# A change to a kernel

A Trainium2 kernel in raw Bass. Each change is traced through the code before it is run; then its result is given, and at the end why.

## The inputs

The reference program's inputs, by name, type and shape:

~~~text
x: float32 [16, 128, 256]
ctx_1024: float32 [16, 128, 256]
fside_BxS2_0: float32 [16, 128]
mask_Bx1xSxS2_bk1: bool [16, 1, 128, 128]
mask_BxS2xS_ik0: int32 [16, 128, 128]
mask_BxS2_ff1: float32 [16, 128]
L0_attn_ln1_w: float32 [256]
L0_attn_ln2_w: float32 [256]
L0_attn_time_decay: float32 [256]
L0_attn_time_first: float32 [256]
L0_attn_time_mix_k: float32 [256]
L0_attn_time_mix_v: float32 [256]
L0_attn_time_mix_r: float32 [256]
L0_attn_W_key: float32 [256, 256]
L0_attn_W_value: float32 [256, 256]
L0_attn_W_recept: float32 [256, 256]
L0_attn_W_out: float32 [256, 256]
L0_attn_time_mix_k2: float32 [256]
L0_attn_time_mix_r2: float32 [256]
L0_attn_W_key2: float32 [256, 1024]
L0_attn_W_value2: float32 [1024, 256]
L0_attn_W_recept2: float32 [256, 256]
L0_xattn_Wq: float32 [256, 256]
L0_xattn_bq: float32 [256]
L0_xattn_Wk: float32 [256, 256]
L0_xattn_bk: float32 [256]
L0_xattn_Wv: float32 [256, 256]
L0_xattn_bv: float32 [256]
L0_xattn_Wo: float32 [256, 256]
L0_xattn_bo: float32 [256]
L0_ffn_W_fc: float32 [1024, 256]
L0_ffn_ln_w: float32 [1024]
L0_ffn_ln_b: float32 [1024]
L0_ffn_W_proj: float32 [256, 1024]
L1_attn_W_attn: float32 [256, 768]
L1_attn_b_attn: float32 [768]
L1_attn_W_proj: float32 [256, 256]
L1_attn_b_proj: float32 [256]
L1_xattn_w_qk: float32 [256, 512]
L1_xattn_b_qk: float32 [512]
L1_xattn_w_value: float32 [256, 256]
L1_xattn_b_value: float32 [256]
L1_xattn_w_off: float32 [256, 128]
L1_xattn_b_off: float32 [128]
L1_xattn_w_attw: float32 [256, 64]
L1_xattn_b_attw: float32 [64]
L1_xattn_w_out: float32 [256, 256]
L1_xattn_b_out: float32 [256]
L1_ffn_router_w: float32 [256, 8]
L1_ffn_router_b: float32 [8]
L1_ffn_routed_w1: float32 [8, 256, 128]
L1_ffn_routed_w3: float32 [8, 256, 128]
L1_ffn_routed_w2: float32 [8, 128, 256]
L1_ffn_shared_w1: float32 [2, 256, 128]
L1_ffn_shared_w3: float32 [2, 256, 128]
L1_ffn_shared_w2: float32 [2, 128, 256]
L2_attn_Wq: float32 [16, 256, 64]
L2_attn_Wk: float32 [16, 256, 64]
L2_attn_Wv: float32 [16, 256, 64]
L2_attn_Wo: float32 [16, 64, 256]
L2_attn_bq: float32 [16, 64]
L2_attn_bk: float32 [16, 64]
L2_attn_bv: float32 [16, 64]
L2_attn_bo: float32 [256]
L2_xattn_ln_w: float32 [256]
L2_xattn_ln_b: float32 [256]
L2_xattn_Wq: float32 [256, 512]
L2_xattn_Wkv: float32 [256, 1024]
L2_xattn_Wout: float32 [512, 256]
L2_ffn_ln1_g: float32 [256]
L2_ffn_ln1_b: float32 [256]
L2_ffn_ln2_g: float32 [256]
L2_ffn_ln2_b: float32 [256]
L2_ffn_wq: float32 [256, 256]
L2_ffn_bq: float32 [256]
L2_ffn_wk: float32 [256, 256]
L2_ffn_bk: float32 [256]
L2_ffn_wv: float32 [256, 256]
L2_ffn_bv: float32 [256]
L2_ffn_wo: float32 [256, 256]
L2_ffn_bo: float32 [256]
L2_ffn_gate_w: float32 [256, 8]
L2_ffn_gate_b: float32 [8]
L2_ffn_w1: float32 [8, 256, 1024]
L2_ffn_b1: float32 [8, 1024]
L2_ffn_w2: float32 [8, 1024, 256]
L2_ffn_b2: float32 [8, 256]
L3_attn_Wv: float32 [256, 512]
L3_attn_bv: float32 [512]
L3_attn_Wg: float32 [256, 512]
L3_attn_bg: float32 [512]
L3_attn_Win: float32 [256, 128]
L3_attn_bin_: float32 [128]
L3_attn_Wout: float32 [512, 256]
L3_attn_bout: float32 [256]
L3_attn_g_qq: float32 [128]
L3_attn_b_qq: float32 [128]
L3_attn_g_qk: float32 [128]
L3_attn_b_qk: float32 [128]
L3_attn_g_lq: float32 [128]
L3_attn_b_lq: float32 [128]
L3_attn_g_lk: float32 [128]
L3_attn_b_lk: float32 [128]
L3_xattn_Wq: float32 [256, 256]
L3_xattn_Wk: float32 [256, 64]
L3_xattn_Wv: float32 [256, 64]
L3_xattn_Wo: float32 [256, 256]
L3_xattn_time_bias_weight: float32 []
L3_ffn_rw1: float32 [256, 1024]
L3_ffn_rb1: float32 [1024]
L3_ffn_rw2: float32 [1024, 8]
L3_ffn_rb2: float32 [8]
L3_ffn_W1: float32 [8, 256, 1024]
L3_ffn_b1: float32 [8, 1024]
L3_ffn_W2: float32 [8, 1024, 256]
L3_ffn_b2: float32 [8, 256]
~~~

## The kernel

This version passes the check below. Parts that the changes do not touch are left out, as marked.

~~~python
import math
import concourse.bass as bass
from concourse import mybir
from contextlib import ExitStack
F32 = mybir.dt.float32
U8 = mybir.dt.uint8
BF16 = mybir.dt.bfloat16
I32 = mybir.dt.int32
ALU = mybir.AluOpType
ACT = mybir.ActivationFunctionType
AX = mybir.AxisListType
P = 128
NB = 16
D = 256
KC = D // P
GR = 4
NG = NB // GR
TG = GR * P
ARENA = 8192
VECS = 2560
LEAD = 3
NE = 8
# ... lines 23 to 29 stand in the diff
def done(n):
    return n + (1 + LEAD)
class Chip:
    def __init__(self, nc, ins, out, ctx):
        self.nc, self.ins, self.out, self.ctx = nc, ins, out, ctx
        self.block_sems = []
        self.X = self.sb("X", [P, NB, D])
# ... lines 37 to 51 left out
        self.pidx = self.sb("pidx", [P, 1])
# ... lines 53 to 55 left out
        self.iota = self.sb("iota", [P, IOTA])
        self.iota_i = self.sb("iota_i", [P, IOTA], I32)
        self.sorted_rows = nc.dram_tensor("sorted_rows", (NE * NB * P, ROW), F32, kind="Internal").ap()
        self.results = nc.dram_tensor("results", ((2 * NB + MAX_TILES) * P, D), F32, kind="Internal").ap()
        self.rows_zeroed = self.lasting_sem("rows_zeroed")
# ... lines 61 to 63 left out
        self.bn = self.sb("bn", [P, NB, 6])
        self.mv = self.sb("mv", [P, NB, 2])
# ... lines 66 to 75 left out
        for part in self.spare:
# ... lines 77 to 90 left out
    def sem(self, name):
        self.block_sems.append(self.nc.alloc_semaphore(name=name))
        return self.block_sems[-1]
# ... lines 94 to 101 left out
        self.chip, self.side = chip, side
        self.loaded = chip.lasting_sem(f"{tag}_weights_loaded")
        self.at = {True: 0, False: 0}
# ... lines 105 to 110 left out
        self.at[big] = o + n
# ... lines 112 to 158 left out
def ln_stats_vector(chip, dve, src, s, twice=False, eps=LN_EPS, second_eps=LN_EPS, have=None, part=slice(0, NB)):
# ... lines 160 to 169 left out
    dve.tensor_scalar(chip.var[:, part], chip.mv[:, part, 1], eps, None, ALU.add).then_inc(s["var_ready"], 1)
# ... lines 171 to 173 left out
    if twice:
# ... lines 175 to 178 left out
        dve.tensor_scalar(chip.var[:, part], chip.rstd2[:, part], second_eps, None, ALU.add).then_inc(s["var_ready"], 1)
# ... lines 180 to 184 left out
def ln_stats_scalar(chip, act, s, twice=False, have=None, part=slice(0, NB)):
    if have == "rstd":
        return
    for n in range(2 if twice else 1):
        act.wait_ge(s["var_ready"], n + 1)
        act.activation(chip.std[:, part], chip.var[:, part], ACT.Sqrt).then_inc(s["std_ready"], 1)
class Head:
    def __init__(self, chip, tag, rows):
        self.chip, self.rows = chip, rows
        self.stats = {n: chip.sem(f"{tag}_head_{n}") for n in ("var_ready", "std_ready")}
        self.rows_ready, self.turned = chip.sem(f"{tag}_head_rows_ready"), chip.sem(f"{tag}_head_turned")
        self.part = slice(0, GR)
    def make_rows(self, dve, src):
        chip = self.chip
        ln_stats_vector(chip, dve, src, self.stats, chip.head_twice, have="mv", part=self.part)
# ... lines 200 to 204 left out
        ln_stats_scalar(self.chip, act, self.stats, self.chip.head_twice, part=self.part)
# ... lines 206 to 227 left out
def setup_block(chip, first):
# ... lines 229 to 232 left out
    with nc.Block() as block:
        @block.gpsimd
        def _(pool):
# ... lines 236 to 241 left out
            pool.iota(chip.iota_i[:, :], pattern=[[1, IOTA]], base=0, channel_multiplier=0).then_inc(iota_ready, 1)
            pool.iota(chip.pidx_i[:, :], pattern=[[1, 1]], base=0, channel_multiplier=1).then_inc(iota_ready, 1)
# ... lines 244 to 275 left out
        def _(sp):
# ... lines 277 to 280 left out
            sp.dma_start(chip.sorted_rows.rearrange("(t p) d -> p t d", p=P),
                         chip.zeros[:, :].unsqueeze(1).to_broadcast([P, NE * NB, ROW])).then_inc(chip.rows_zeroed, 16)
# ... lines 283 to 296 left out
PAIR = 2
PT = PAIR * P
# ... lines 299 to 301 left out
def attention_block(chip, plan, w, prefetch, have_stats, leave_twice):
# ... lines 303 to 307 left out
    CS = C // S
# ... lines 309 to 330 left out
    at, number = {}, {}
# ... lines 332 to 356 left out
    with ExitStack() as scope:
        sb = lambda n, s, d=F32: chip.block_sb(f"{t_}_{n}", s, d, scope)
        sem = lambda n: chip.sem(f"{t_}_{n}")
        yn = sb("yn", [P, PAIR, D])
# ... lines 361 to 381 left out
        own = chip.block_of[16]
# ... lines 383 to 430 left out
        ct_ready, wide_ready, gap_ready, log_ready = sem("ct_ready"), sem("wide_ready"), sem("gap_ready"), sem("log_ready")
# ... lines 432 to 449 left out
        with nc.Block() as block:
# ... lines 451 to 476 left out
            def _(pe):
# ... lines 478 to 527 left out
                def score(t):
# ... lines 529 to 544 left out
                    if small:
                        for half in range(2):
                            for a in range(2):
                                rows, cols = slice(64 * a, 64 * a + 64), slice(half * PT, half * PT + PT)
# ... lines 549 to 552 left out
                    else:
                        for h in range(HEADS):
                            c, rows = st * CS + h // 2, slice(64 * (h % 2), 64 * (h % 2) + 64)
# ... lines 556 to 627 left out
            def _(dve):
# ... lines 629 to 643 left out
                def make_valid(g):
# ... lines 645 to 651 left out
                    else:
# ... lines 653 to 655 left out
                        dve.tensor_scalar(valid[:, :, :], raw[:, g % 2, :, :], 0.0, None, ALU.not_equal).then_inc(valid_ready, 1)
                def empty(x):
# ... lines 658 to 700 left out
                    elif kind == "t":
# ... lines 702 to 705 left out
                        dve.sem_inc(gap_ready, 1)
# ... lines 707 to 741 left out
                for t in range(T + VALUES + 2):
# ... lines 743 to 755 left out
                    if 0 <= t - 1 < T:
# ... lines 757 to 764 left out
                        dve.reciprocal(rinv[:, u % (TURN + 1), :], rsum[:, u % 2, :]).then_inc(rinv_ready, 1)
# ... lines 766 to 784 left out
            def _(pool):
                w.wait(pool)
                rows = chip.X if plan.residual == "X" else chip.Y
# ... lines 788 to 796 left out
                def next_rows(g):
# ... lines 798 to 800 left out
                    normalise(g, yn[:, :, :], scale).then_inc(yn_ready, 1)
# ... lines 802 to 831 left out
            def _(act):
# ... lines 833 to 879 left out
                if plan.mask == "timebias":
                    for n in range(NB // 4):
                        act.wait_ge(gap_ready, n + 1)
# ... lines 883 to 894 left out
                for t in range(T + VALUES + 2):
# ... lines 896 to 900 left out
                    if t < T:
                        exps(t, 1)
                        if plan.mask == "support":
                            act.activation(padt[:, t % 2, :], nmx[:, t % 2, :], ACT.Exp, bias=pad_logit[:, 0:1]).then_inc(pads_done, 1)
# ... lines 905 to 979 left out
    def __init__(self, tag, names, hidden, keep, deep_router=False, from_y=False):
        self.tag, self.names, self.hidden, self.keep = tag, names, hidden, keep
        self.deep_router, self.from_y = deep_router, from_y
def sorted_experts_block(chip, plan, w, prefetch, have_stats):
    nc, t, keep = chip.nc, plan.tag, plan.keep
    side, deep = w.side, plan.deep_router
    F, TOK = plan.hidden, NB * P
    NT = NB * keep + NE - 1
# ... lines 988 to 992 left out
    last = prefetch is None
    flat_y = chip.Y[:, :, :].rearrange("p b d -> p (b d)")
    with ExitStack() as scope:
        chip.spare = [[chip.vecs[side], w.at[False]], [chip.vecs[1 - side], 0]]
        own = lambda n, s, d=F32: chip.block_sb(f"{t}_{n}", s, d, scope)
        sem = lambda n: chip.sem(f"{t}_{n}")
        yn = chip.sb(f"{t}_yn", [P, NB, ROW], F32, scope)
# ... lines 1000 to 1008 left out
        best, best2 = own("best", [P, NB]), own("best2", [P, NB])
# ... lines 1010 to 1012 left out
        place_i = [own(f"place{c}_i", [P, NB], mybir.dt.uint32) for c in range(keep)]
        e, g1 = own("e", [P, NB]), own("g1", [P, NB])
        lower, wide = own("lower", [P, NE, NE]), own("wide", [P, NT, NE])
        count, ntiles, end, begin, cut, shift = [own(n, [P, NE]) for n in ("count", "ntiles", "end", "begin", "cut", "shift")]
        exceeds, thresholds = own("exceeds", [P, NE, NB]), own("thresholds", [P, NB])
# ... lines 1018 to 1030 stand in the diff
        table = chip.sorted_rows
        results = chip.results
        hbank = [chip.ps(f"{t}_hidden{i}", scope) for i in range(2)]
        tbank = [chip.ps(f"{t}_hiddenT{i}", scope) for i in range(2)]
        obank = [chip.ps(f"{t}_out{i}", scope) for i in range(2)]
# ... lines 1036 to 1044 left out
        logits_ready, logits_read = sem("logits_ready"), sem("logits_read")
        hot_ready, ranks_ready, ranks_read = sem("hot_ready"), sem("ranks_ready"), sem("ranks_read")
        places_ready = sem("places_ready")
# ... lines 1048 to 1053 stand in the diff
        h_filled = [sem("h0_filled"), sem("h1_filled")]
# ... lines 1055 to 1068 stand in the diff
                    if n in late:
                        sp.wait_ge(logits_ready, NG)
                    for dst, part in expert_loads(chip, plan, e, side):
                        sp.dma_start(dst, part).then_inc(w.v["landed"], 16)
                def load(n):
# ... lines 1074 to 1076 left out
                    at = sp.value_load(row_at[0:1, n:n + 1], min_val=0, max_val=NE * TOK - P)
                    sp.dma_start(rows[:, n % 2, :], table[bass.ds(at, P), :]).then_inc(rows_in[n % 2], 16)
                sp.wait_ge(owners_ready, 1)
                sp.wait_ge(scattered, 16 * NB * keep)
                for n in range(NT):
# ... lines 1082 to 1099 stand in the diff
                def turn_rows(g):
                    pe.wait_ge(yn_ready, g + 1 - first_turned)
                    for kc in range(KC):
                        if g > first_turned:
                            pe.wait_ge(yT_ready[kc], g - first_turned)
                        for j in range(GR):
                            mm = pe.transpose(obank[kc][:, j * P:(j + 1) * P], yn[:, g * GR + j, kc * P:(kc + 1) * P], chip.ident[:, :])
# ... lines 1107 to 1148 left out
                def rank(g):
# ... lines 1150 to 1152 left out
                    mine = hot[:, g * GR:(g + 1) * GR, :].rearrange("p b e -> p (b e)")
# ... lines 1154 to 1207 left out
                def first_layer(n, at):
                    pe.wait_ge(rowsT_ready, n + 1)
                    for a in range(2):
                        if n:
                            pe.wait_ge(h_copied[a], n)
                        for kc in range(KC):
                            mm = pe.matmul(hbank[a][:, :], rowsT[:, n % 2, kc, :], chip.room[:, bass.ds(at + (kc * F + a * half_f), half_f)],
                                           start=(kc == 0), stop=(kc == KC - 1))
                        mm.then_inc(h_filled[a], 1)
                def turn_hidden(n):
                    for a in range(2):
                        pe.wait_ge(h_copied[a], n + 1)
                        if n:
                            pe.wait_ge(hT_ready[a], n)
                        for q in range(HS):
                            mm = pe.transpose(tbank[a][:, q * P:(q + 1) * P], h[:, a, q * P:(q + 1) * P], chip.ident[:, :])
# ... lines 1224 to 1230 stand in the diff
                        mm = pe.matmul(obank[n % 2][:, 0:D], hT[:, f, :], chip.room[:, bass.ds(at + (SLOT // 2 + f * D), D)],
                                       start=(f == 0), stop=(f == HC - 1))
                    mm.then_inc(out_filled, 1)
# ... lines 1234 to 1256 left out
            def _(dve):
# ... lines 1258 to 1264 left out
                def add_y(g):
                    mine = slice(g * GR, (g + 1) * GR)
# ... lines 1267 to 1281 left out
                def empty_yT(g):
                    dve.wait_ge(y_turned, KC * (g - first_turned) + 1)
                    y_affine(dve, 0, yT[:, 0, g * TG:(g + 1) * TG], obank[0][:, :]).then_inc(yT_ready[0], 1)
# ... lines 1285 to 1294 left out
                    empty_yT(1)
                if deep and first_turned:
                    normalise(0)
# ... lines 1298 to 1311 stand in the diff
                def first_max(g, best, onehot, at):
                    mine = slice(g * GR, (g + 1) * GR)
                    dve.tensor_reduce(best[:, mine], lg[:, mine, :], AX.X, ALU.max)
                    dve.drain()
                    dve.tensor_tensor(hit[:, :, :], lg[:, mine, :], best[:, mine].unsqueeze(2).to_broadcast([P, GR, NE]), ALU.is_equal)
# ... lines 1317 to 1323 left out
                def choose(g):
                    mine = slice(g * GR, (g + 1) * GR)
                    dve.wait_ge(logits_ready, g + 1)
                    dve.tensor_copy(lg[:, mine, :], lbank[:, g * GR * NE:(g + 1) * GR * NE].rearrange("p (b e) -> p b e", b=GR)).then_inc(logits_read, 1)
                    dve.drain()
                    first_max(g, best, one, yn[:, mine, D + 1])
                    if keep == 2:
                        dve.scalar_tensor_tensor(out=lg[:, mine, :], in0=one[:, mine, :], scalar=-1e30, in1=lg[:, mine, :], op0=ALU.mult, op1=ALU.add)
                        dve.drain()
                        first_max(g, best2, two, place_f[:, 0, :])
                        dve.tensor_tensor(hot[:, mine, :], one[:, mine, :], two[:, mine, :], ALU.add)
                    else:
# ... lines 1336 to 1344 stand in the diff
                                      first_row[:, :].unsqueeze(1).to_broadcast([P, GR, NE]), ALU.add).then_inc(ranks_read, 1)
                    dve.drain()
                    for c in range(keep):
                        dve.tensor_tensor(chosen[:, c, :, :], place[:, :, :], (one, two)[c][:, mine, :], ALU.mult)
                    dve.drain()
                    for c in range(keep):
                        dve.tensor_reduce(place_f[:, c, :], chosen[:, c, :, :], AX.X, ALU.add)
                    dve.drain()
                    for c in range(keep):
                        dve.tensor_copy(place_i[c][:, mine], place_f[:, c, :])
# ... lines 1355 to 1427 left out
                dve.scalar_tensor_tensor(out=limit[:, :], in0=chip.iota[:, 0:NT], scalar=-float(P), in1=limit[:, :], op0=ALU.mult, op1=ALU.add)
                dve.tensor_scalar(owner[:, :], owner[:, :], -float(NE), None, ALU.add)
                dve.tensor_scalar(dump[:, :], chip.iota[:, 0:NT], float(P), dump_row[:, 0:1], ALU.mult, ALU.add)
                dve.drain()
                dve.tensor_scalar(real[:, :], limit[:, :], chip.pidx[:, 0:1], None, ALU.is_gt)
                dve.drain()
# ... lines 1434 to 1440 stand in the diff
                    dve.drain()
                    dve.reciprocal(g1[:, :], g1[:, :])
                    dve.drain()
                    dve.tensor_tensor(e[:, :], e[:, :], g1[:, :], ALU.mult)
# ... lines 1445 to 1454 left out
                    dve.wait_ge(h_filled[0], n + 1)
                    dve.tensor_copy(h[:, 0, :], hbank[0][:, :]).then_inc(h_copied[0], 1)
                def aim(n):
# ... lines 1458 to 1464 stand in the diff
                    else:
                        dve.tensor_copy(dest_f[:, par, 1:2], rows[:, par, D:D + 1])
                    dve.drain()
                    dve.scalar_tensor_tensor(out=dest[:, par:par + 1], in0=dest_f[:, par, 1:2], scalar=real[:, n:n + 1], in1=dump[:, n:n + 1], op0=ALU.mult, op1=ALU.add).then_inc(dest_ready, 1)
                def relu(n):
                    at = dve.value_load(bias_at[0:1, n:n + 1], min_val=0, max_val=(NE - 1) * HC)
                    dve.wait_ge(hT_filled[0], n + 1)
                    for q in range(HS):
                        op = dve.tensor_scalar(hT[:, q, :], tbank[0][:, q * P:(q + 1) * P], w.v["b1"][:, bass.ds(at + q, 1)], 0.0, ALU.add, ALU.max)
                    op.then_inc(hT_ready[0], 1)
                def empty_out(n):
                    at = dve.value_load(b2_at[0:1, n:n + 1], min_val=0, max_val=(NE - 1) * D)
# ... lines 1477 to 1483 stand in the diff
                for n in range(NT):
                    if n + 1 < NT:
                        empty_rows(n + 1)
                    relu(n)
                    if n + 1 < NT:
# ... lines 1489 to 1495 stand in the diff
                        op = dve.tensor_tensor(chip.X[:, mine, :], chip.X[:, mine, :], back[0][:, mine, :], ALU.add)
                    else:
                        for c, weight in enumerate((g1, e)):
                            if c:
                                dve.drain()
                            for b in range(g * GR, (g + 1) * GR):
# ... lines 1502 to 1514 stand in the diff
                    squares = chip.mv.rearrange("p (g j) n -> p g j n", j=GR)[:, :, 2:GR, 1]
                    dve.tensor_scalar(squares, squares, 1.0 / D, None, ALU.mult)
                    dve.drain()
                    ln_stats_vector(chip, dve, chip.X, final, have="mv")
            @block.scalar
            def _(act):
                ln_stats_scalar(chip, act, s, have=have_stats)
                w.wait(act)
# ... lines 1523 to 1528 stand in the diff
                    for k in range(NG * HC):
                        g, f = divmod(k, HC)
                        act.wait_ge(r_filled, k + 1)
# ... lines 1532 to 1542 stand in the diff
                    act.wait_ge(h_filled[1], n + 1)
                    act.copy(h[:, 1, :], hbank[1][:, :]).then_inc(h_copied[1], 1)
                def relu(n):
                    at = act.value_load(bias_at[0:1, n:n + 1], min_val=0, max_val=(NE - 1) * HC)
                    act.wait_ge(hT_filled[1], n + 1)
                    for q in range(HS):
                        op = act.activation(hT[:, HS + q, :], tbank[1][:, q * P:(q + 1) * P], ACT.Relu, bias=w.v["b1"][:, bass.ds(at + (HS + q), 1)])
# ... lines 1550 to 1556 left out
                if not last:
                    act.preload_act_table(ACT.Sqrt)
                    for g in range(NG):
                        act.wait_ge(combined, g + 1)
# ... lines 1561 to 1565 left out
                        op.then_inc(summed, 1)
# ... lines 1567 to 1569 left out
            def _(pool):
                pool.wait_ge(chip.rows_zeroed, 16)
                for g in range(NG):
                    pool.wait_ge(places_ready, g + 1)
                    for c in range(keep):
# ... lines 1575 to 1585 stand in the diff
    NT = NB * keep + NE - 1
    NR = 6
    SETS = [(g * GR, (g + 1) * GR) for g in range(NG)]
    WX = 3 * D
    with ExitStack() as scope:
        own = lambda n, s, d=F32: chip.block_sb(f"{t}_{n}", s, d, scope)
        sem = lambda n: chip.sem(f"{t}_{n}")
        yn = own("yn", [P, NB, ROW])
        yT = own("yT", [P, KC, NB * P])
        back = [yT.rearrange("p c t -> p (c t)").rearrange("p (b d) -> p b d", b=NB), own("back1", [P, NB, D])]
# ... lines 1596 to 1598 left out
        rows = own("rows", [P, NR, ROW])
        rowsT = own("rowsT", [P, 2, KC, P])
        act_h, h, hT = own("act_h", [P, 2, P]), own("h", [P, 2, P]), own("hT", [P, 2, P])
        result = own("result", [P, NR, D])
# ... lines 1603 to 1609 left out
        best, best2 = own("best", [P, NB]), own("best2", [P, NB])
# ... lines 1611 to 1614 left out
        e, g1 = own("e", [P, NB]), own("g1", [P, NB])
# ... lines 1616 to 1618 left out
        owner, scaled, limit, real, dump = [own(n, [P, NT]) for n in ("owner", "scaled", "limit", "real", "dump")]
        dump_row = own("dump_row", [P, 1])
        weights_at, row_at = [own(n, [P, NT], I32) for n in ("weights_at", "row_at")]
        other, dest_f, dest_g = own("other", [P, 3]), own("dest_f", [P, 3]), own("dest_g", [P, 3])
        dest = own("dest", [P, NR], mybir.dt.uint32)
        weights = w.v["all"]
        table, results = chip.sorted_rows, chip.results
# ... lines 1626 to 1638 left out
        ranks_read, combined, summed = sem("ranks_read"), sem("combined"), sem("summed")
        gap_ready, exp_ready, owners_ready = sem("gap_ready"), sem("exp_ready"), sem("owners_ready")
# ... lines 1641 to 1643 left out
        rows_in = [sem(f"rows{i}_in") for i in range(NR)]
# ... lines 1645 to 1647 left out
        out_filled, out_ready, dest_ready = sem("out_filled"), sem("out_ready"), sem("dest_ready")
        returned = [sem(f"returned{i}") for i in range(NR)]
        gathered = [sem(f"gathered{g}") for g in range(NG)]
        with nc.Block() as block:
            @block.sync
            def _(sp):
# ... lines 1654 to 1656 left out
                sp.wait_ge(scattered, 16 * NB * keep)
                for n in range(NT):
# ... lines 1659 to 1662 left out
                    sp.dma_start(rows[:, n % NR, :], table[bass.ds(at, P), :]).then_inc(rows_in[n % NR], 16)
                for i in range(NR):
                    sp.wait_ge(returned[i], 16 * len(range(i, NT, NR)))
                for g in range(NG):
                    for c in range(keep):
                        part = results[c * TOK:(c + 1) * TOK, :].rearrange("(s b) d -> s b d", b=NB)[:, g * GR:(g + 1) * GR, :]
                        sp.dma_start(back[c][:, g * GR:(g + 1) * GR, :], part).then_inc(gathered[g], 16)
            @block.tensor
            def _(pe):
# ... lines 1672 to 1700 left out
                def rank(i):
# ... lines 1702 to 1705 left out
                    mine = hot[:, b0:b1, :].rearrange("p b e -> p (b e)")
# ... lines 1707 to 1759 left out
                def second_layer(n):
                    at = pe.value_load(weights_at[0:1, n:n + 1], min_val=0, max_val=(NE - 1) * WX)
                    pe.wait_ge(hT_ready, n + 1)
                    if n >= 2:
                        pe.wait_ge(out_ready, n - 1)
                    pe.matmul(out_bank[n % 2][:, 0:D], hT[:, n % 2, :], flat[:, bass.ds(at + 2 * D, D)], start=True, stop=True).then_inc(out_filled, 1)
# ... lines 1766 to 1808 left out
            def _(dve):
# ... lines 1810 to 1892 left out
                experts = chip.iota[:, 0:NE]
                dve.tensor_scalar(dump_row[:, 0:1], chip.pidx[:, 0:1], float(NB), None, ALU.mult)
                dve.tensor_tensor(lower[:, :, :], experts.unsqueeze(2).to_broadcast([P, NE, NE]), experts.unsqueeze(1).to_broadcast([P, NE, NE]), ALU.is_ge)
# ... lines 1896 to 1902 stand in the diff
                dve.drain()
                dve.tensor_scalar(dump_row[:, 0:1], chip.pidx[:, 0:1], float(keep * TOK), None, ALU.add)
                empty_lT(0)
# ... lines 1906 to 1925 left out
                dve.tensor_tensor(e[:, :], best2[:, :], best[:, :], ALU.subtract).then_inc(gap_ready, 1)
# ... lines 1927 to 1987 left out
                def aim(m):
# ... lines 1989 to 2000 left out
                    dve.tensor_tensor(dest[:, at], dest_g[:, :], dump[:, n:n + 3], ALU.add).then_inc(dest_ready, 1)
                for k in range(NT + 1):
# ... lines 2003 to 2008 left out
                    if k == 3:
                        dve.wait_ge(exp_ready, 1)
# ... lines 2011 to 2022 left out
                def combine(g):
                    dve.wait_ge(gathered[g], 16 * keep)
                    mine = range(g * GR, (g + 1) * GR)
# ... lines 2026 to 2031 left out
                    op.then_inc(combined, 1)
                def variances(g):
                    dve.wait_ge(summed, g + 1)
# ... lines 2035 to 2048 left out
            def _(act):
# ... lines 2050 to 2067 left out
                for g in range(NG):
# ... lines 2069 to 2074 left out
                    if g == NG - 1:
                        act.preload_act_table(ACT.Exp)
                        act.wait_ge(gap_ready, 1)
                        act.activation(e[:, :], e[:, :], ACT.Exp).then_inc(exp_ready, 1)
# ... lines 2079 to 2081 left out
                def gate(n):
# ... lines 2083 to 2086 left out
                def empty_hidden(n):
                    act.wait_ge(hT_filled, n + 1)
                    if n >= 2:
                        act.wait_ge(out_filled, n - 1)
                    act.copy(hT[:, n % 2, :], hT_bank[n % 2][:, 0:P]).then_inc(hT_ready, 1)
                def empty_out(n):
                    act.wait_ge(out_filled, n + 1)
                    if n >= NR:
                        act.wait_ge(returned[n % NR], n // NR * 16)
                    act.copy(result[:, n % NR, :], out_bank[n % 2][:, 0:D]).then_inc(out_ready, 1)
# ... lines 2097 to 2104 left out
                def sum_up(g):
                    mine = range(g * GR, (g + 1) * GR)
                    act.wait_ge(combined, g + 1)
# ... lines 2108 to 2112 left out
                    op.then_inc(summed, 1)
# ... lines 2114 to 2120 left out
            def _(pool):
                pool.wait_ge(chip.rows_zeroed, 16)
                for i, (b0, b1) in enumerate(SETS):
                    pool.wait_ge(places_ready, i + 1)
                    for c in range(keep):
                        for b in range(b0, b1):
                            pool.indirect_dma_start(table[:, :], bass.IndirectOffsetOnAxis(place_i[c][:, b:b + 1], 0),
                                                    yn[:, b, :], None).then_inc(scattered, 16)
                for n in range(NT):
                    pool.wait_ge(dest_ready, n // 3 + 1)
                    pool.wait_ge(out_ready, n + 1)
                    pool.indirect_dma_start(results[0:keep * TOK + NT * P, :], bass.IndirectOffsetOnAxis(dest[:, n % NR:n % NR + 1], 0),
                                            result[:, n % NR, :], None).then_inc(returned[n % NR], 16)
# ... lines 2134 to 2146 left out
    at = (e + 2 * side) % NE * SLOT
# ... lines 2148 to 2186 left out
def gau_block(chip, w, prefetch, have_stats):
    nc = chip.nc
    INNER, CH = 512, 64
    OC = INNER // P
    with ExitStack() as scope:
        sb = lambda n, s, d=F32: chip.block_sb(f"gau_{n}", s, d, scope)
        sem = lambda n: chip.sem(f"gau_{n}")
        yn = sb("yn", [P, GR, D])
# ... lines 2195 to 2198 left out
        gate = sb("gate", [P, GR, INNER])
# ... lines 2200 to 2222 left out
        with nc.Block() as block:
# ... lines 2224 to 2308 left out
            def _(dve):
# ... lines 2310 to 2346 left out
                def bias_gate(n):
                    dve.wait_ge(gate_filled, n + 1)
                    dve.tensor_tensor(gate[:, n % GR, :], gate_bank[:, :], w.v["bg"], ALU.add).then_inc(gate_biased, 1)
                def multiply(n):
# ... lines 2351 to 2354 left out
                    dve.tensor_tensor(o[:, n % 2, :], o_bank[n % 2][:, :], gate[:, n % GR, :], ALU.mult).then_inc(o_ready, 1)
# ... lines 2356 to 2404 left out
            def _(act):
# ... lines 2406 to 2426 left out
                def silu_gate(n):
                    act.wait_ge(gate_biased, n + 1)
                    act.activation(gate[:, n % GR, :], gate[:, n % GR, :], ACT.Silu).then_inc(gate_ready, 1)
# ... lines 2430 to 2452 left out
def ternary_ffn_block(chip, w, prefetch, have_stats):
    nc = chip.nc
    F = 1024
# ... lines 2456 to 2458 left out
    with ExitStack() as scope:
        sb = lambda n, s, d=F32: chip.block_sb(f"l0f_{n}", s, d, scope)
        sem = lambda n: chip.sem(f"l0f_{n}")
# ... lines 2462 to 2468 left out
        yn = sb("yn", [P, GR, D])
# ... lines 2470 to 2480 left out
        obank = [chip.ps(f"l0f_out{i}", scope) for i in range(2)]
# ... lines 2482 to 2490 left out
        out_filled, out_added = sem("out_filled"), sem("out_added")
# ... lines 2492 to 2515 left out
        with nc.Block() as block:
# ... lines 2517 to 2521 left out
            def _(pe):
# ... lines 2523 to 2568 left out
                def second_layer(g, j):
# ... lines 2570 to 2580 left out
                    mm.then_inc(out_filled, 1)
                if not first_turned:
                    turn_rows(0)
                for m in range(2):
                    pe.wait_ge(mags_ready, m + 1)
                    pe.matmul(obank[m][:, 0:1], allones, rowsum[:, m:m + 1], start=True, stop=True).then_inc(sums_ready, 1)
# ... lines 2587 to 2623 left out
            def _(dve):
# ... lines 2625 to 2664 left out
                def add(b):
                    dve.wait_ge(out_filled, b + 1)
                    dve.tensor_tensor(chip.X[:, b, :], chip.X[:, b, :], obank[b % 2][:, 0:D], ALU.add).then_inc(out_added, 1)
# ... lines 2668 to 2679 left out
                for i in range(2):
                    ternary(0, fc, slice(i * HALF_W, (i + 1) * HALF_W)).then_inc(fc_ready, 1)
# ... lines 2682 to 2686 left out
                ternary(1, w.v["proj"].rearrange("p c n -> p (c n)"), slice(0, FC * D)).then_inc(proj_ready, 1)
# ... lines 2688 to 2775 left out
def deform_block(chip, w, prefetch, have_stats):
# ... lines 2777 to 2781 left out
    NR = NJ - 1
# ... lines 2783 to 2786 left out
    with ExitStack() as scope:
        sb = lambda n, s, d=F32: chip.block_sb(f"l1x_{n}", s, d, scope)
        sem = lambda n: chip.sem(f"l1x_{n}")
# ... lines 2790 to 2793 left out
        yn = sb("yn", [P, GR, D])
# ... lines 2795 to 2821 left out
        logits_ready, exp_ready = sem("logits_ready"), sem("exp_ready")
# ... lines 2823 to 2846 left out
        with nc.Block() as block:
# ... lines 2848 to 2962 left out
            def _(dve):
                dve.tensor_scalar(chip.var[:, :], chip.mv[:, :, 1], LN_EPS, None, ALU.add).then_inc(s["var_ready"], 1)
# ... lines 2965 to 2980 left out
                dve.tensor_scalar(selector[KS - 1:KS, :, :], chip.iota[KS - 1:KS, 0:NR].unsqueeze(1).to_broadcast([1, HALF, NR]), -1.0, -float(P // 2), ALU.mult, ALU.add).then_inc(selector_ready, 1)
# ... lines 2982 to 2997 left out
                def place_points(g):
# ... lines 2999 to 3008 left out
                    dve.tensor_tensor(by_head(aw[:, g % 2, :, :]), by_head(logit), per_head(amax).unsqueeze(3).to_broadcast([P, GR, H, NPT]), ALU.subtract).then_inc(logits_ready, 1)
# ... lines 3010 to 3017 left out
                    dve.tensor_tensor(parts[:, :, :, 2 * HALF:3 * HALF], halves(rest[:, :, :]), parts[:, :, :, HALF:2 * HALF], ALU.subtract).then_inc(parts_ready, 1)
                def weigh_points(g):
# ... lines 3020 to 3022 left out
                    dve.wait_ge(exp_ready, g + 1)
# ... lines 3024 to 3117 left out
            def _(act):
# ... lines 3119 to 3134 left out
                def exp(g):
                    act.wait_ge(logits_ready, g + 1)
                    act.activation(aw[:, g % 2, :, :], aw[:, g % 2, :, :], ACT.Exp).then_inc(exp_ready, 1)
# ... lines 3138 to 3142 left out
                def weigh(n, i):
                    those = slice(i * HALF, (i + 1) * HALF)
                    act.drain()
                    act.activation(hat[:, n % 2, those, :], hat[:, n % 2, those, :], ACT.Relu, bias=1.0, scale=-1.0).then_inc(hat_ready, 1)
# ... lines 3147 to 3213 left out
def rwkv_block(chip, w, prefetch, have_stats):
    nc = chip.nc
    W1 = P + 1
    F = 1024
    FC = F // P
    with ExitStack() as scope:
        sb = lambda n, s, d=F32: chip.block_sb(f"rwkv_{n}", s, d, scope)
        sem = lambda n: chip.sem(f"rwkv_{n}")
# ... lines 3222 to 3275 left out
        with nc.Block() as block:
# ... lines 3277 to 3381 left out
            def _(dve):
# ... lines 3383 to 3387 left out
                def double_stats(b0, b1, steps):
# ... lines 3389 to 3392 left out
                    dve.tensor_scalar(chip.var[:, r], chip.mv[:, r, 1], LN_EPS, None, ALU.add).then_inc(steps["var_ready"], 1)
# ... lines 3394 to 3465 left out
                def add_out(a):
                    dve.wait_ge(y_ready, a + 1)
                    for q in range(2):
                        rows = y[:, 2 * q:2 * q + 2, :].rearrange("p j d -> p (j d)")
                        dve.wait_ge(o_filled, 2 * a + q + 1)
                        dve.tensor_tensor(rows, rows, pair_bank[q][:, :], ALU.add).then_inc(y_added, 1)
# ... lines 3472 to 3501 left out
                for t in range(NG + 1):
# ... lines 3503 to 3508 left out
                    if c == NG - 1 and head:
                        dve.wait_ge(chip.rows_zeroed, 16)
# ... lines 3511 to 3575 left out
            def _(act):
# ... lines 3577 to 3593 left out
                def exps(a, m):
# ... lines 3595 to 3599 left out
                    act.activation(eku[:, m, :], k_bank[:, :], ACT.Exp, bias=w.v["time_first"][:, m:m + 1]).then_inc(exps_ready, 1)
# ... lines 3601 to 3613 left out
                act.activation(decay[:, :], w.v["time_decay"], ACT.Exp).then_inc(decay_step, 1)
# ... lines 3615 to 3676 left out
        chip = Chip(nc, ins, out, ctx)
# ... lines 3678 to 3709 left out
~~~

## The check

Each version is built for the chip and then run in the instruction-level simulator with its race detector on. The run must end, and the outputs must be finite and agree with the reference within bounds. A version can fail by a data race, a semaphore race, a deadlock, NaN or inf, wrong values, a read of memory that it has not written, or a refusal by the build. The simulator fills memory that was never written with NaN and refuses most reads of bytes that still belong to an earlier tile.

## Change 1, to the kernel above

~~~diff
--- before.py
+++ after.py
@@ -23,7 +23,7 @@
 MAX_TILES = 2 * NB + NE - 1
 IOTA = 64
 FMAX = 3.0e38
-ROW = D + 2
+ROW = D + 4
 LN_EPS = 1e-5
 BIG = 2.0 ** 100
 STAGES = range(0, 12)
@@ -1018,13 +1018,17 @@
         owner, wrap, scaled, limit = [own(n, [P, NT]) for n in ("owner", "wrap", "scaled", "limit")]
         real, dump = [own(n, [P, NT]) for n in ("real", "dump")]
         dump_row = own("dump_row", [P, 1])
-        weights_at, bias_at, b2_at, row_at = [own(n, [P, NT], I32) for n in ("weights_at", "bias_at", "b2_at", "row_at")]
+        weights_at, bias_at, b2_at = [own(n, [P, NT], I32) for n in ("weights_at", "bias_at", "b2_at")]
+        row_at = chip.iota_i[:, 0:NT]
         dest_f, dest = own("dest_f", [P, 2, 2]), own("dest", [P, 2], mybir.dt.uint32)
         h = flat_y[:, 0:F].rearrange("p (a f) -> p a f", a=2)
         hT = flat_y[:, F:2 * F].rearrange("p (f t) -> p f t", f=HC)
         rows = flat_y[:, 2 * F:2 * F + 2 * ROW].rearrange("p (a d) -> p a d", a=2)
         rowsT = flat_y[:, 2 * F + 2 * ROW:2 * F + 2 * ROW + 2 * D].rearrange("p (a c t) -> p a c t", a=2, c=KC)
         result = flat_y[:, 2 * F + 2 * ROW + 2 * D:2 * F + 2 * ROW + 4 * D].rearrange("p (a d) -> p a d", a=2)
+        so_far = flat_y[:, 2 * F + 2 * ROW + 4 * D:2 * F + 2 * ROW + 5 * D]
+        gate = own("gate", [P, 2, 2]) if last else None
+        final_rows = chip.out.rearrange("b s d -> (b s) d")
         back = [chip.Y, chip.room[:, 0:NB * D].rearrange("p (b d) -> p b d", b=NB)]
         first_turned = 1 if chip.has_head else 0
         y_of = lambda g: chip.head if g < first_turned else yT[:, :, g * TG:(g + 1) * TG]
@@ -1048,6 +1052,7 @@
         gap_ready, exp_ready = sem("gap_ready"), sem("exp_ready")
         owners_ready = sem("owners_ready")
         scattered = sem("scattered")
+        x_stored, fetched, added = sem("x_stored"), sem("fetched"), sem("added")
         rows_in = [sem("rows0_in"), sem("rows1_in")]
         turned = sem("turned")
         rowsT_ready = sem("rowsT_ready")
@@ -1055,14 +1060,17 @@
         h_copied = [sem("h0_copied"), sem("h1_copied")]
         hT_filled = [sem("hT0_filled"), sem("hT1_filled")]
         hT_ready = [sem("hT0_ready"), sem("hT1_ready")]
-        out_filled, out_ready = sem("out_filled"), sem("out_ready")
+        out_filled, out_emptied, out_ready = sem("out_filled"), sem("out_emptied"), sem("out_ready")
         dest_ready = sem("dest_ready")
         returned = [sem("returned0"), sem("returned1")]
         gathered = [sem(f"gathered{g}") for g in range(NG)]
-        combined, stored, summed = sem("combined"), sem("stored"), sem("summed")
+        combined, summed = sem("combined"), sem("summed")
         with nc.Block() as block:
             @block.sync
             def _(sp):
+                if last:
+                    for g in range(NG):
+                        sp.dma_start(chip.out[g * GR:(g + 1) * GR].rearrange("b s d -> s b d"), chip.X[:, g * GR:(g + 1) * GR, :]).then_inc(x_stored, 16)
                 ahead = len(w.streams) // 2
                 rest = [(e, (e + 2 * side) % NE) for e in range(ahead, NE)]
                 for e, n in [r for r in rest if r[1] not in late] + [r for r in rest if r[1] in late]:
@@ -1082,18 +1090,15 @@
                     load(n)
                 for par in range(2):
                     sp.wait_ge(returned[par], 16 * ((NT + 1 - par) // 2))
-                for g in range(NG):
-                    for c in range(keep):
-                        part = results[c * TOK:(c + 1) * TOK, :].rearrange("(s b) d -> s b d", b=NB)[:, g * GR:(g + 1) * GR, :]
-                        sp.dma_start(back[c][:, g * GR:(g + 1) * GR, :], part).then_inc(gathered[g], 16)
-                if prefetch:
+                if last:
+                    sp.wait_ge(x_stored, 16 * NG)
+                    sp.wait_ge(chip.rows_zeroed, 16)
+                else:
+                    for g in range(NG):
+                        for c in range(keep):
+                            part = results[c * TOK:(c + 1) * TOK, :].rearrange("(s b) d -> s b d", b=NB)[:, g * GR:(g + 1) * GR, :]
+                            sp.dma_start(back[c][:, g * GR:(g + 1) * GR, :], part).then_inc(gathered[g], 16)
                     prefetch.load(sp)
-                if last:
-                    for g in range(NG):
-                        sp.wait_ge(combined, g + 1)
-                        sp.dma_start(chip.out[g * GR:(g + 1) * GR].rearrange("b s d -> s b d"), chip.X[:, g * GR:(g + 1) * GR, :]).then_inc(stored, 16)
-                    sp.wait_ge(chip.rows_zeroed, 16)
-                    sp.wait_ge(stored, 16 * NG)
             @block.tensor
             def _(pe):
                 w.wait(pe)
@@ -1224,7 +1229,7 @@
                         mm.then_inc(hT_filled[a], 1)
                 def second_layer(n, at):
                     if n >= 2:
-                        pe.wait_ge(out_ready, n - 1)
+                        pe.wait_ge(out_emptied if last else out_ready, n - 1)
                     for f in range(HC):
                         if f % HS == 0:
                             pe.wait_ge(hT_ready[f // HS], n + 1)
@@ -1298,14 +1303,14 @@
                 if not deep:
                     normalise(1)
                 experts = chip.iota[:, 0:NE]
-                dve.tensor_scalar(dump_row[:, 0:1], chip.pidx[:, 0:1], float(NB), None, ALU.mult)
+                dve.tensor_scalar(dump_row[:, 0:1], chip.pidx[:, 0:1], 1.0 if last else float(NB), None, ALU.mult)
                 dve.tensor_tensor(lower[:, :, :], experts.unsqueeze(2).to_broadcast([P, NE, NE]), experts.unsqueeze(1).to_broadcast([P, NE, NE]), ALU.is_ge)
                 dve.tensor_scalar(thresholds[:, :], chip.iota[:, 0:NB], float(P), None, ALU.mult)
                 dve.tensor_scalar(ranks[:, :], experts, -float(NE), None, ALU.add)
                 dve.tensor_scalar(first_row[:, :], experts, float(TOK), None, ALU.mult)
                 dve.drain()
-                dve.tensor_scalar(yn[:, :, D], chip.iota[:, 0:NB], 1.0, dump_row[:, 0:1], ALU.mult, ALU.add)
-                dve.memset(yn[:, :, D + 1], 0.0)
+                dve.tensor_scalar(yn[:, :, D], chip.iota[:, 0:NB], float(P) if last else 1.0, dump_row[:, 0:1], ALU.mult, ALU.add)
+                dve.memset(yn[:, :, D + 1:ROW], 0.0)
                 dve.drain()
                 dve.tensor_scalar(dump_row[:, 0:1], chip.pidx[:, 0:1], float(keep * TOK), None, ALU.add)
                 dve.memset(hot_sum[:, :], 0.0)
@@ -1336,9 +1341,21 @@
                         dve.tensor_copy(hot[:, mine, :], one[:, mine, :])
                     dve.drain()
                     dve.sem_inc(hot_ready, 1)
+                    if last:
+                        dve.tensor_tensor(yn[:, mine, D + 3], best2[:, mine], best[:, mine], ALU.subtract).then_inc(gap_ready, 1)
+                def weigh(g):
+                    mine = slice(g * GR, (g + 1) * GR)
+                    dve.wait_ge(exp_ready, g + 1)
+                    dve.tensor_scalar(g1[:, mine], yn[:, mine, D + 3], 1.0, None, ALU.add)
+                    dve.drain()
+                    dve.reciprocal(yn[:, mine, D + 2], g1[:, mine])
+                    dve.drain()
+                    dve.tensor_tensor(yn[:, mine, D + 3], yn[:, mine, D + 3], yn[:, mine, D + 2], ALU.mult)
                 def send(g):
                     mine = slice(g * GR, (g + 1) * GR)
                     dve.wait_ge(ranks_ready, g + 1)
+                    if last:
+                        weigh(g)
                     if g == NG - 1:
                         dve.tensor_copy(count[:, :], rbank[:, GR * NE:GR * NE + NE])
                     dve.tensor_tensor(place[:, :, :], rbank[:, 0:GR * NE].rearrange("p (b e) -> p b e", b=GR),
@@ -1434,7 +1451,7 @@
                 dve.tensor_tensor(limit[:, :], dump[:, :], real[:, :], ALU.mult)
                 dve.drain()
                 dve.tensor_tensor(dump[:, :], dump[:, :], limit[:, :], ALU.subtract)
-                if keep == 2:
+                if keep == 2 and not last:
                     dve.tensor_tensor(e[:, :], best2[:, :], best[:, :], ALU.subtract).then_inc(gap_ready, 1)
                     dve.wait_ge(exp_ready, 1)
                     dve.tensor_scalar(g1[:, :], e[:, :], 1.0, None, ALU.add)
@@ -1458,7 +1475,16 @@
                     par = n % 2
                     if n >= 2:
                         dve.wait_ge(returned[par], n // 2 * 16)
-                    if keep == 2:
+                    if last:
+                        dve.tensor_tensor(dest_f[:, par, 0:1], rows[:, par, D + 1:D + 2], owner[:, n:n + 1], ALU.is_equal)
+                        dve.tensor_tensor(gate[:, par, 1:2], rows[:, par, D + 1:D + 2], owner[:, n:n + 1], ALU.not_equal)
+                        dve.tensor_copy(dest_f[:, par, 1:2], rows[:, par, D:D + 1])
+                        dve.drain()
+                        dve.tensor_tensor(dest_f[:, par, 0:1], dest_f[:, par, 0:1], rows[:, par, D + 2:D + 3], ALU.mult)
+                        dve.drain()
+                        dve.scalar_tensor_tensor(out=gate[:, par, 0:1], in0=gate[:, par, 1:2], scalar=rows[:, par, D + 3:D + 4], in1=dest_f[:, par, 0:1],
+                                                 op0=ALU.mult, op1=ALU.add)
+                    elif keep == 2:
                         dve.tensor_tensor(dest_f[:, par, 0:1], rows[:, par, D + 1:D + 2], owner[:, n:n + 1], ALU.not_equal)
                         dve.drain()
                         dve.scalar_tensor_tensor(out=dest_f[:, par, 1:2], in0=dest_f[:, par, 0:1], scalar=float(TOK), in1=rows[:, par, D:D + 1], op0=ALU.mult, op1=ALU.add)
@@ -1477,7 +1503,14 @@
                     dve.wait_ge(out_filled, n + 1)
                     if n >= 2:
                         dve.wait_ge(returned[n % 2], n // 2 * 16)
-                    dve.tensor_tensor(result[:, n % 2, :], obank[n % 2][:, 0:D], w.v["b2"][:, bass.ds(at, D)], ALU.add).then_inc(out_ready, 1)
+                    op = dve.tensor_tensor(result[:, n % 2, :], obank[n % 2][:, 0:D], w.v["b2"][:, bass.ds(at, D)], ALU.add)
+                    if last:
+                        op.then_inc(out_emptied, 1)
+                        dve.drain()
+                        dve.wait_ge(fetched, 16 * (n + 1))
+                        op = dve.scalar_tensor_tensor(out=result[:, n % 2, :], in0=result[:, n % 2, :], scalar=gate[:, n % 2, 0:1], in1=so_far,
+                                                      op0=ALU.mult, op1=ALU.add)
+                    op.then_inc(out_ready, 1)
                 empty_rows(0)
                 aim(0)
                 empty_hidden(0)
@@ -1489,7 +1522,7 @@
                         aim(n + 1)
                         empty_hidden(n + 1)
                     empty_out(n)
-                for g in range(NG):
+                for g in range(0 if last else NG):
                     dve.wait_ge(gathered[g], 16 * keep)
                     mine = slice(g * GR, (g + 1) * GR)
                     if keep == 1:
@@ -1502,13 +1535,12 @@
                                 op = dve.scalar_tensor_tensor(out=chip.X[:, b, :], in0=back[c][:, b, :], scalar=weight[:, b:b + 1],
                                                               in1=chip.X[:, b, :], op0=ALU.mult, op1=ALU.add)
                     op.then_inc(combined, 1)
-                    if not last:
-                        dve.drain()
-                        for b in range(g * GR, g * GR + 2):
-                            dve.bn_stats(chip.bn[:, b, :], chip.X[:, b, :])
-                        dve.drain()
-                        for b in range(g * GR, g * GR + 2):
-                            dve.bn_aggr(chip.mv[:, b, :], chip.bn[:, b, :])
+                    dve.drain()
+                    for b in range(g * GR, g * GR + 2):
+                        dve.bn_stats(chip.bn[:, b, :], chip.X[:, b, :])
+                    dve.drain()
+                    for b in range(g * GR, g * GR + 2):
+                        dve.bn_aggr(chip.mv[:, b, :], chip.bn[:, b, :])
                 dve.drain()
                 if not last:
                     dve.wait_ge(summed, NG)
@@ -1523,6 +1555,10 @@
                 def empty_yT(g, kc):
                     act.wait_ge(y_turned, KC * (g - first_turned) + kc + 1)
                     y_affine(act, kc, yT[:, kc, g * TG:(g + 1) * TG], obank[kc][:, :]).then_inc(yT_ready[kc], 1)
+                def open_gap(g):
+                    mine = slice(g * GR, (g + 1) * GR)
+                    act.wait_ge(gap_ready, g + 1)
+                    act.activation(yn[:, mine, D + 3], yn[:, mine, D + 3], ACT.Exp).then_inc(exp_ready, 1)
                 if deep:
                     if not first_turned:
                         empty_yT(0, 1)
@@ -1532,11 +1568,15 @@
                         act.activation(rT[:, f, :], hbank[k % 2][:, :], ACT.Relu, bias=w.v["rb1"][:, f:f + 1]).then_inc(r_emptied, 1)
                         if f == 4 and g + 1 < NG:
                             empty_yT(g + 1, 1)
+                        if f == 6 and g and last:
+                            open_gap(g - 1)
+                    if last:
+                        open_gap(NG - 1)
                 else:
                     for g in range(first_turned, NG):
                         for kc in range(KC):
                             empty_yT(g, kc)
-                if keep == 2:
+                if keep == 2 and not last:
                     act.wait_ge(gap_ready, 1)
                     act.activation(e[:, :], e[:, :], ACT.Exp).then_inc(exp_ready, 1)
                 def empty_hidden(n):
@@ -1575,11 +1615,23 @@
                         for b in range(g * GR, (g + 1) * GR):
                             pool.indirect_dma_start(table[:, :], bass.IndirectOffsetOnAxis(place_i[c][:, b:b + 1], 0),
                                                     yn[:, b, :], None).then_inc(scattered, 16)
+                if last:
+                    pool.wait_ge(x_stored, 16 * NG)
                 for n in range(NT):
                     pool.wait_ge(dest_ready, n + 1)
+                    if last:
+                        if n:
+                            pool.wait_ge(out_ready, n)
+                            pool.wait_ge(returned[(n - 1) % 2], ((n - 1) // 2 + 1) * 16)
+                        pool.indirect_dma_start(so_far, None, final_rows, bass.IndirectOffsetOnAxis(dest[:, n % 2:n % 2 + 1], 0),
+                                                bounds_check=TOK - 1, oob_is_err=False).then_inc(fetched, 16)
                     pool.wait_ge(out_ready, n + 1)
-                    pool.indirect_dma_start(results[0:keep * TOK + NT * P, :], bass.IndirectOffsetOnAxis(dest[:, n % 2:n % 2 + 1], 0),
-                                            result[:, n % 2, :], None).then_inc(returned[n % 2], 16)
+                    if last:
+                        pool.indirect_dma_start(final_rows, bass.IndirectOffsetOnAxis(dest[:, n % 2:n % 2 + 1], 0), result[:, n % 2, :], None,
+                                                bounds_check=TOK - 1, oob_is_err=False).then_inc(returned[n % 2], 16)
+                    else:
+                        pool.indirect_dma_start(results[0:keep * TOK + NT * P, :], bass.IndirectOffsetOnAxis(dest[:, n % 2:n % 2 + 1], 0),
+                                                result[:, n % 2, :], None).then_inc(returned[n % 2], 16)
 def routed_block(chip, plan, w, prefetch, have_stats):
     nc, t, keep = chip.nc, plan.tag, 2
     TOK = NB * P
@@ -1896,7 +1948,7 @@
                 dve.tensor_scalar(thresholds[:, :], chip.iota[:, 0:NB], float(P), None, ALU.mult)
                 dve.tensor_scalar(ranks[:, :], experts, -float(NE), None, ALU.add)
                 dve.tensor_scalar(first_row[:, :], experts, float(TOK), None, ALU.mult)
-                dve.memset(yn[:, :, D + 1], 0.0)
+                dve.memset(yn[:, :, D + 1:ROW], 0.0)
                 dve.memset(hot_sum[:, :], 0.0)
                 dve.drain()
                 dve.tensor_scalar(yn[:, :, D], chip.iota[:, 0:NB], 1.0, dump_row[:, 0:1], ALU.mult, ALU.add)
~~~

### Trace

1. Hunks in order.
- `ROW` goes from D+2 to D+4 (260): `sorted_rows`, `zeros` broadcast, `yn`, `rows` grow.
- `row_at` becomes a view of `chip.iota_i`; new `so_far` in `flat_y`, `gate`, `final_rows`.
- New semaphores `x_stored`, `fetched`, `added`, `out_emptied`; `stored` removed.
- SP, when `last`: stores X to `chip.out` at block start; gather-back and final store removed.
- PE `second_layer` waits on `out_emptied` when `last`.
- DVE: token index `b*P+p` when `last`; memset of `D+1:ROW`.
- DVE `choose` writes the gap to `yn[..., D+3]`; `weigh` inside `send`.
- Old gap and exp steps skipped when `last`.
- `aim` computes `gate`; `empty_out` adds `so_far`; combine loop empty when `last`.
- ACT `open_gap`.
- Pool: gather from `final_rows`, scatter to `final_rows`.
- `routed_block` memset widened.

2. Space. `flat_y` holds NB·D = 4096 floats. `so_far` ends at 2F + 520 + 1280; with F = 1024 that is 3848, inside. F of the plan is not printed. `yn` grows by 16·2·4 = 128 bytes per partition; `row_at` frees about 156 bytes. The total cannot be formed. The shape of `chip.zeros` is left out.

3. `row_at` in `iota_i`. NT = 39 ≤ IOTA = 64, dtype I32. The write of `row_at` is left out; SP reads it after `owners_ready`. Printed compute code reads `chip.iota`, the float copy, never `iota_i` after setup. No printed line conflicts.

4. Early X store. SP reads `chip.X` from block start. Does DVE write X in this block? `add_y` and `normalise` bodies are left out, so whether `from_y` adds into X in the last block cannot be decided from the printed lines. The printed writes to X sit in the combine loop, which is `range(0)` when `last`. The suspicion stays open but unsupported.

5. Token index. `dump_row` = p·1, `yn[:, b, D]` = b·128 + p. `final_rows` is `(b s) d`, and X is stored as `s b d`, so row b·128+s is X[s, b]. The indices agree. Dump rows start at `keep * TOK` = 4096 > `bounds_check` 2047, so they are skipped.

6. Gap chain. `choose(g)` writes `D+3` after `dve.drain()`, then `gap_ready` = g+1. `open_gap(g)` waits g+1, writes exp, `exp_ready` = g+1. `weigh(g)` waits g+1, drains between dependent ops. `D+2` = 1/(1+e), `D+3` = e/(1+e). The drain after the `place` op follows before `places_ready`, so Pool's scatter of `yn` sees the weights. The memset of `D+1:ROW` is followed by a drain. In `weigh` the first op reads `D+3`, the third writes it after two drains.

7. Cycle between ACT and DVE? In the deep path `open_gap(g-1)` stands at f == 6 of group g. It needs `choose(g-1)`, which needs `logits_ready` ≥ g, which needs ACT's relus of group g−1, all earlier in ACT's stream. `empty_yT(g+1, 1)` at f == 4 precedes it. `send(g)` needs `open_gap(g)`, hence ACT at (g+1, 6), hence `yT` of group g+1 from DVE. The DVE order of `normalise`, `empty_yT`, `choose`, `send` is left out. With g = 1, 2, 3 and the trailing call, four gaps are opened, provided HC > 6. A non-deep last plan would never open a gap; the plan is not printed, and the code is written for deep with `keep == 2`.

8. Main loop, by hand. DVE: `aim(0)` gives `dest_ready` = 1. Pool n=0: `x_stored` ≥ 64, gather, `fetched` = 16. DVE: `aim(1)`, then `empty_out(0)`: `out_emptied` = 1, drain, `fetched` ≥ 16, `out_ready` = 1. Pool scatters, `returned0` = 16. Pool n=1: `out_ready` ≥ 1, `returned0` ≥ 16, gather, `fetched` = 32. DVE `aim(2)` waits `returned0` ≥ 16, which needs only `out_ready` = 1, already given. n=20: Pool waits `returned1` ≥ (9+1)·16 = 160, the tenth odd scatter (n=19). n=38: `returned1` ≥ 19·16 = 304; `fetched` ≥ 624. SP ends on `returned0` ≥ 320, `returned1` ≥ 304, matching 20 and 19 scatters. No cycle.

9. Hazards in that loop. `so_far` is rewritten by gather n only after `out_ready` ≥ n, the completion of its reader. Only one gather is in flight, so the shared `fetched` count is unambiguous. Gather n reads `chip.out` after scatter n−1 completes, as the Trainium skill, DMA: Bandwidth & Descriptors, requires for a DMA reading what another wrote. Scatter n follows `out_ready` n+1, which follows gather n. A token meets each expert once, so real indices within one tile are unique.

10. `dest[par]` rewritten by `aim(n+2)` after `returned[par]`, which follows both DMAs of trip n. `gate[par, 0]` is written in `aim(n)`, drained, read in `empty_out(n)`; rewritten in `aim(n+2)` after the same `returned` wait, which follows `out_ready` n+1. Inside `aim`, `dest_f[par, 0]` is written, drained, rewritten in place, drained, read. `result[par]` is rewritten after `returned[par]`.

11. PSUM. `obank[n%2]` is read by the op that increments `out_emptied`; PE trip n waits n−1, the read of trip n−2, same bank. Closed by that wait.

12. Who writes `so_far` before its first read? Gather 0 writes only partitions whose index is in bounds. If tile 0 is not full, padding partitions are skipped, yet the DVE op reads all 128. Those bytes belong to `chip.Y`, which earlier blocks use as a residual (`rows = chip.X if plan.residual == "X" else chip.Y`), so under that tensor name they hold written data. Padding results go to dump indices and are dropped. A NaN would arise only if Y blocks 14 to 15 were never written. With 4096 assignments over 8 experts, expert 0 holds about 512 rows, so tile 0 is most likely full and writes every partition.

13. Does the gather into `so_far` clash with earlier users of Y in this block? Gather 0 follows `dest_ready`, after all `send` steps on DVE, which follow every group's normalisation. `rows` and `result` reuse Y in the same phase.

14. Gate values. `owner` has NE subtracted, and `ranks` = experts − NE feeds the `D+1` column; `is_equal` selects g1 for the first choice, `not_equal` selects e·g1. Padding rows are zero, giving a finite gate. Output = X + g1·y1 + e·g1·y2, summed in expert order. For the non-last block `prefetch.load(sp)` and the statistics are unchanged; `combined` loses both increment and wait when `last`.

15. Weighing. No printed line shows a fault. Open points rest on omitted code: the order of `send` against the deep router, a possible X write by `add_y`, the width of `zeros`. The riskiest new access is the gather from `final_rows` into the single `so_far`, closed by `pool.wait_ge(out_ready, n)` and `pool.wait_ge(returned[(n - 1) % 2], ...)`. The version is expected to pass.

Verdict before the run: it passes the check (chance of passing: 66 in 100).

### Result

The version passed the check. It also gave the right result on a Trainium2 chip.

## Why change 1 passed

A near version read memory that it had not written, or went out of bounds:

~~~text
RuntimeError: Attempt to read data for sbuf tensor l2fm_yn (id: 77) accessed memory that's potentially conflicting with
  - l2x_raw (line 71, 
~~~

From that version to this one:

~~~diff
--- before.py
+++ after.py
@@ -1311,5 +1311,5 @@
                 dve.drain()
                 dve.tensor_scalar(yn[:, :, D], chip.iota[:, 0:NB], float(P) if last else 1.0, dump_row[:, 0:1], ALU.mult, ALU.add)
-                dve.memset(yn[:, :, D + 1], 0.0)
+                dve.memset(yn[:, :, D + 1:ROW], 0.0)
                 dve.drain()
                 dve.tensor_scalar(dump_row[:, 0:1], chip.pidx[:, 0:1], float(keep * TOK), None, ALU.add)
@@ -1949,5 +1949,5 @@
                 dve.tensor_scalar(ranks[:, :], experts, -float(NE), None, ALU.add)
                 dve.tensor_scalar(first_row[:, :], experts, float(TOK), None, ALU.mult)
-                dve.memset(yn[:, :, D + 1], 0.0)
+                dve.memset(yn[:, :, D + 1:ROW], 0.0)
                 dve.memset(hot_sum[:, :], 0.0)
                 dve.drain()
~~~

The exposed place was the scatter of whole token rows, `pool.indirect_dma_start(table[:, :], ..., yn[:, b, :], None)`, which now reads `ROW` = 260 columns. Only a `last` block fills columns `D + 2` and `D + 3`, in `choose`, `open_gap` and `weigh`. In the other expert blocks no printed line but `dve.memset(yn[:, :, D + 1:ROW], 0.0)` writes them, and a `dve.drain()` follows it.

In the passing kernel `ROW = D + 2`, so the write of column `D` and `dve.memset(yn[:, :, D + 1], 0.0)` covered every extra column. The near version kept that narrow memset, leaving 8 bytes per row unwritten under `yn`. The message fits: a read of `l2fm_yn` met bytes still belonging to `l2x_raw`. It names neither instruction nor function; the reader is likely the scatter, and `l2fm` may be either expert block, so either hunk may be the one hit.

The rule comes from the message and from the check's description: the simulator refuses most reads of bytes that an earlier tile still owns. The near version on a chip: not run.

The trace in hindsight. The trace passed over the line that the near version shows to matter. Step 6 noted the memset only as "followed by a drain", and no step asked who writes `D + 2` and `D + 3` of `yn` when `last` is false. Steps 8 to 11 closed the gather and scatter chain, and their counts hold.

Step 14 is false in "Padding rows are zero": the one printed zeroing of `sorted_rows` is in setup, and earlier expert blocks scatter into that table, so padding can hold their rows.

Steps 2, 3, 4, 7, 12 and 13 rested on left-out lines or a guess. The pass settles the `zeros` width, the early store of X and the order of `send`, for these inputs.

To carry over. When a row width shared by several blocks grows, find each DMA that reads the whole row and check that every block, not just the one using the new columns, writes those columns under that tile's name first.
